# A change to a kernel

A Trainium2 kernel in raw Bass. Each change is traced through the code before it is run; then its result is given, and at the end why.

## The inputs

From the reference program:

~~~python
kernel_name = 'mk_seq_postln_d1_jaxref_r8_00c926'
~~~

The reference program's inputs, by name, type and shape:

~~~text
L0_attn_src: float32 [4, 1024, 128]
L0_attn_ln1_g: float32 [128]
L0_attn_ln1_b: float32 [128]
L0_attn_ln2_g: float32 [128]
L0_attn_ln2_b: float32 [128]
L0_attn_W1: float32 [128, 512]
L0_attn_b1: float32 [512]
L0_attn_W2: float32 [512, 128]
L0_attn_b2: float32 [128]
L0_ffn_w_q: float32 [128, 2048]
L0_ffn_bn_gamma: float32 [2048]
L0_ffn_bn_beta: float32 [2048]
L0_ffn_keys: float32 [8, 32, 2, 128]
L0_ffn_down_embed: float32 [1024, 128]
L0_ffn_up_embed: float32 [1024, 128]
~~~

## The kernel

This version passes the check below. Parts that the changes do not touch are left out, as marked.

~~~python
import itertools
from contextlib import ExitStack
import concourse.bass as bass
from concourse import mybir
ALU = mybir.AluOpType
ACT = mybir.ActivationFunctionType
AX_X = mybir.AxisListType.X
F32 = mybir.dt.float32
BF16 = mybir.dt.bfloat16
F16 = mybir.dt.float16
P = 128
HEADS = 16
DH = 8
W = 32
WIN = 3 * W
GROUPS = 4
BLOCKS = P // W
VW = DH + 1
FF = 512
FC = FF // P
PK_HEADS = 8
KEYS = 32
TOPK = 8
EXPERTS = KEYS * KEYS
EC = EXPERTS // P
PH = 2 * PK_HEADS
EPS = 1e-5
TERMS = 4
CANDS = 28
GROUP = KEYS // 4
QB = 3
Q_SPLIT = (slice(0, 3 * QB), slice(3 * QB, PH))
MASKED = -1e30
SLACK = 2.0 ** -21
TABLES = "natural_log_exp_and_others"
def attention_and_product_keys(nc, x, x_wrapped, xT_wrapped, ln1_g, ln1_b, ln2_g, ln2_b, w1, b1, w2, b2, w_q, w_qT,
                               gamma, beta, keysT, downT, up, out):
    tokens = x.shape[0]
    NT = tokens // P
    NQ = NT // 4
    PAIRS = NT // 2
    T = xT_wrapped.shape[1]
    ROWS = 100
    PLACES = ((0, 0), (64, 12))
    KEY_COLS = 2 * P + 2 * W
    PART = HEADS * KEY_COLS
    CHUNKS = ((0, 2), (2, 4), (4, 8), (8, 12), (12, 16))
    COLS = [slice(2 * P * lo, 2 * P * (hi - 1) + KEY_COLS) for lo, hi in CHUNKS]
    WIDTH = [cols.stop - cols.start for cols in COLS]
    with ExitStack() as ctx:
        def sb(name, shape, dt=F32):
            return ctx.enter_context(nc.sbuf_tensor(name, shape, dt))
        def sem(name):
            return ctx.enter_context(nc.semaphore(name))
        def two(name, shape, dt=F32):
            return [sb(f"{name}{p}", shape, dt) for p in range(2)]
        def two_sems(name):
            return [sem(f"{name}{p}") for p in range(2)]
        ps = ctx.enter_context(nc.psum_tensor("ps", [P, 8, 512], F32))
        terms = nc.dram_tensor("terms", (PAIRS, 5 * DH, PART), BF16, kind="Internal").ap()
        ident = sb("ident", [P, P])
        ident_bf = sb("ident_bf", [P, P], BF16)
        ones = sb("ones", [P, P])
        zeros = sb("zeros", [P, P + 1], BF16)
# ... lines 65 to 67 left out
        band = sb("band", [W, WIN])
        mask = sb("mask", [P, 5 * BLOCKS * WIN], BF16)
        ln1_g_col = sb("ln1_g_col", [P, 1])
        ln1_b_col = sb("ln1_b_col", [P, 1])
# ... lines 72 to 94 left out
        TILE_KEYS = P + 2 * W
# ... lines 96 to 106 left out
        SCORES = GROUPS * BLOCKS * WIN
        PADDED = GROUPS * BLOCKS * P
# ... lines 109 to 163 left out
        def halves(flat):
            return [flat[:, p * EXPERTS:(p + 1) * EXPERTS] for p in range(2)]
# ... lines 166 to 243 left out
        w_sim_done = sem("w_sim_done")
        c_step = sem("c_step")
        w_sim_copied = sem("w_sim_copied")
        blocks_zeroed = sem("blocks_zeroed")
# ... lines 248 to 280 left out
        N_WEIGHTS = 15
        block = ctx.enter_context(nc.Block())
        def need(eng, s, n):
            if not isinstance(n, int) or n > 0:
                eng.wait_ge(s, n)
        def hold(eng):
            eng.sem_inc(seq, 1)
        def over_pairs(eng, n, body):
            body(0, True, False)
            with eng.Fori(1, n - 1) as i:
                body(i, False, False)
            body(n - 1, False, True)
        def bcast(ap, dim, n):
            wide = ap.unsqueeze(dim)
            return wide.broadcast_to([n if d == dim else size for d, size in enumerate(wide.shape)])
        def stretch(ap, n):
            return ap.broadcast_to(list(ap.shape[:-1]) + [n])
        def have(t):
            return not isinstance(t, int) or 0 <= t < NT
        def over_tiles(eng, body):
            for i in (-1, 0, 1):
                body(i)
            with eng.Fori(2, PAIRS - 2) as i:
                body(i)
            for i in (PAIRS - 2, PAIRS - 1, PAIRS):
                body(i)
        def tok(t, n=P):
            return bass.ds(t * P, n)
        @block.sync
        def _(sp):
            for c in range(5):
                sp.dma_start(x_f32[c], xT_wrapped[:, COLS[c]]).then_inc(x_f32_in[c], 16)
            def load_weights():
                row = lambda v: v.rearrange("(a d) -> a d", a=1).broadcast_to([P, P])
                col = lambda v: v.rearrange("(d a) -> d a", a=1)
                return iter((
                    (ln1_g_col[:], col(ln1_g)), (ln1_b_col[:], col(ln1_b)), (ln2_g_all[:], row(ln2_g)),
                    (ln2_b_all[:], row(ln2_b)), (b2_col[:], col(b2)),
                    (b1_col[:], b1), (w1_sb[:], w1), (w2_sb[:], w2.rearrange("(c p) d -> p c d", p=P)),
                    (wq_sb[:], w_q), (wqT_sb[:], w_qT), (keysT_sb[:], keysT), (gamma_sb[:], gamma), (beta_sb[:], beta),
                    (downT_sb[:], downT), (up_sb[:], up),
                ))
            def keep_terms(c):
                sp.wait_ge(x_split, c + 1)
                for i in range(*CHUNKS[c]):
                    src = x_terms[c][:, :, 2 * P * (i - CHUNKS[c][0]):2 * P * (i - CHUNKS[c][0]) + KEY_COLS]
                    for at, n in ((0, 3), (3, 2)):
                        dst = terms[i, DH * at:DH * (at + n)].rearrange("(a c) (h t) -> (c h) a t", a=n, t=KEY_COLS)
                        sp.dma_start(dst, src[:, 0:n]).then_inc(terms_out[c], 16)
            def rows(i):
                u = i % 2
                for flat, step in ((q_flat[u], 0), (k_flat[u], DH)):
                    for place, first in PLACES:
                        at = terms[i, first:first + 1]
                        sp.dma_start(flat[place:place + 36], bass.AP(at.tensor, at.offset, [[PART, 12], [step * PART, 3],
                                                                                            [1, PART]])
                                     ).then_inc(rows_in[u], 16)
            def x_load(t, p, n=2):
                need(sp, mid_ready, t - 1)
                at = x_wrapped[bass.ds(t * P, P), :]
                sp.dma_start(x_tile[p][:, 0:n], bass.AP(at.tensor, at.offset, [[P, P], [2 * W * P, n], [1, P]])
                             ).then_inc(x_in[p], 16)
            weights = load_weights()
# ... lines 344 to 368 left out
            def b2_loads(i, first, last):
                for q in range(2):
                    n = 2 * i + q
                    need(sp, xlnb_ready, n - 1)
                    sp.dma_start(x4[q][:], x[bass.ds(n * 512, 512), :].rearrange("(a p) d -> p a d", p=P)
                                 ).then_inc(x4_in[q], 16)
            over_pairs(sp, NQ // 2, b2_loads)
            sp.wait_ge(x3T_copied, NQ)
            sp.wait_ge(blocks_zeroed, NQ)
            def x_columns(t, p):
                need(sp, sim_done, t - 1)
                hold(sp)
                sp.dma_start(xT_tile[p][:], xT[:, tok(t)]).then_inc(xT_in[p], 16)
            def fill_blocks(t, p):
                sp.wait_ge(rightT_done, t + 1)
                hold(sp)
                need(sp, outer_done, 2 * (t - 1))
                hold(sp)
                for q in range(4):
                    rows = slice(32 * q, 32 * q + 32)
                    sp.dma_start(blocks_flat[p][rows, q], rightT_flat[p][rows]).then_inc(blocks_in[p], 16)
            def store(t, p):
                sp.wait_ge(out_ready, t + 1)
                hold(sp)
                sp.dma_start(out[tok(t), :], out_tile[p][:]).then_inc(stored[p], 16)
            x_columns(0, 0)
            def d_dma(i):
                for p in range(2):
                    t, o = 2 * i + p, 1 - p
                    if have(t + 3):
                        x_columns(t + 3, o)
                    if have(t - 3):
                        store(t - 3, o)
                    if have(t):
                        fill_blocks(t, p)
# ... lines 404 to 408 left out
        def _(pool):
# ... lines 410 to 433 left out
            def heads_of(flat):
                return flat.rearrange("p (h d) -> p h d", d=DH)
            def edge_values(t, i, p):
                pool.wait_ge(x_in[p], 16 * (i + 1))
                need(pool, pv_done, GROUPS * (t - 1))
                hold(pool)
                nc.gpsimd.tensor_copy(v_edge[p][:, :, 0:DH], heads_of(x_tile[p][:, 0])).then_inc(edge_ready, 1)
            def mid_values(t, p):
                pool.wait_ge(edge_ready, t + 1)
                need(pool, r1_done, t - 1)
                hold(pool)
                nc.gpsimd.tensor_copy(v_mid[p][:, :, 0:DH], heads_of(x_tile[p][:, 1])).then_inc(mid_ready, 1)
            def copy_rows(t, j, k):
                p, u = k % 2, k // 2
                if p == 0:
                    pool.wait_ge(rows_in[u], 64 * (j + 1))
                need(pool, scores_done, GROUPS * (t - 1))
                hold(pool)
                at = p * (P // 2)
                nc.gpsimd.tensor_copy(q_words[p], q_pairs[u][:, :, at + W // 2:at + W // 2 + P // 2]).then_inc(rows_ready, 1)
                nc.gpsimd.tensor_copy(k_words[p], k_pairs[u][:, :, at:at + TILE_KEYS // 2]).then_inc(rows_ready, 1)
            def b1_operands(j, first, last):
                for k in range(4):
                    t, i, p = 4 * j + k, 2 * j + k // 2, k % 2
                    edge_values(t + 1, i + p, 1 - p)
                    if not (last and k > 0):
                        copy_rows(t + 3, j + (k + 3) // 4, (k + 3) % 4)
                    if not (last and k == 3):
                        mid_values(t + 1, 1 - p)
            copy_rows(0, 0, 0)
# ... lines 464 to 466 left out
            copy_rows(2, 0, 2)
            over_pairs(pool, NQ, b1_operands)
            pool.wait_ge(weights_in, 16 * N_WEIGHTS)
            def rsqrt(k, lo, hi):
                pool.wait_ge(var_done, k + 1)
                hold(pool)
                nc.gpsimd.tensor_tensor(rstd[:, 4 * lo:4 * hi], var_eps[:, 4 * lo:4 * hi], minus_half[:, 4 * lo:4 * hi],
                                        ALU.pow).then_inc(rstd_done, 1)
            def ln3_shifts(n, k):
                pool.wait_ge(rstd_done, k + 1)
                hold(pool)
                nc.gpsimd.tensor_tensor(ln3_shift[:], minus_mean[:], rstd[:, 8:12], ALU.mult).then_inc(shift3_ready, 1)
            def x_and_bias(n, i, q):
                pool.wait_ge(x4_in[q], 16 * (i + 1))
                need(pool, r3_done, n - 1)
                hold(pool)
                nc.gpsimd.tensor_tensor(x_lnb[q][:], x4[q][:], bcast(ln2_b_all[:], 1, 4), ALU.add
                                        ).then_inc(xlnb_ready, 1)
# ... lines 485 to 487 left out
            def b2_pool(i, first, last):
                for q in range(2):
                    n = 2 * i + q
                    rsqrt(2 * n + 1, 2 if last else 1, 2 if first and q == 0 else 3)
                    if not (first and q == 0):
                        ln3_shifts(n - 1, 2 * n + 1)
                    rsqrt(2 * n + 2, 0, 1)
                    if not (last and q == 1):
                        x_and_bias(n + 1, i + q, 1 - q)
                    nc.gpsimd.tensor_copy(arena[:, bass.ds(n * EXPERTS, EXPERTS)].rearrange("p (a d) -> p a d", d=P),
                                          bcast(zeros[:, 0:P], 1, EC)).then_inc(blocks_zeroed, 1)
            over_pairs(pool, NQ // 2, b2_pool)
            rsqrt(2 * NQ + 1, 2, 3)
            ln3_shifts(NQ - 1, 2 * NQ + 1)
            for part, ks in enumerate(Q_SPLIT):
                pool.wait_ge(q_var_done, part + 1)
# ... lines 504 to 514 left out
                nc.gpsimd.tensor_copy(limits[p][:, :, 2:5:2].rearrange("p h a -> p a h"),
                                      top_rel[:, :, 1].rearrange("p (a h) -> p a h", a=2))
                nc.gpsimd.tensor_copy(limits[p][:, :, 7:10:2], stretch(top_rel[:, 0:PK_HEADS, 1:2], 2))
                nc.gpsimd.tensor_tensor(cand[:, :, 0:16].rearrange("p h (a b) -> p h a b", a=2),
                                        bcast(xs[:, :, 0:2], 3, TOPK), bcast(ys, 2, 2), ALU.add)
                nc.gpsimd.tensor_tensor(cand[:, :, 16:CANDS].rearrange("p h (a b) -> p h a b", b=2),
                                        bcast(xs[:, :, 2:TOPK], 3, 2), bcast(ys[:, :, 0:2], 2, TOPK - 2), ALU.add
                                        ).then_inc(cand_ready, 1)
            def thresholds(t, p):
                pool.wait_ge(best_done, t + 1)
                hold(pool)
                theta = limits[p][:, :, 6:7]
                nc.gpsimd.tensor_scalar(theta, best[p][:, :, TOPK - 1:TOPK], 1.0 + SLACK, -SLACK, ALU.mult, ALU.add
                                        ).then_inc(theta_done, 1)
                pool.wait_ge(theta_done, t + 1)
                hold(pool)
                nc.gpsimd.tensor_tensor(limits[p][:, :, 5:9:3], stretch(theta, 2), limits[p][:, :, 2:5:2], ALU.subtract
                                        ).then_inc(limits_done, 1)
            def scale_right(t, p):
                pool.wait_ge(rz_done, t + 1)
                pool.wait_ge(relexp_done, t + 1)
                hold(pool)
                ey = rel_exp[p][:, PK_HEADS:PH, :]
                nc.gpsimd.tensor_tensor(ey, ey, bcast(rz[p][:], 2, KEYS), ALU.mult).then_inc(scaled, 1)
                pool.wait_ge(scaled, t + 1)
                pool.wait_ge(masked, 2 * t + 1)
                hold(pool)
                nc.gpsimd.tensor_tensor(right[p], right[p], bcast(ey.rearrange("p h j -> p j h"), 3, TERMS), ALU.mult
                                        ).then_inc(right_ready, 1)
            def classes(t, p):
                pool.wait_ge(masked, 2 * t + 2)
                hold(pool)
                nc.gpsimd.tensor_tensor(left[p][:, :, :, 0:TERMS - 1], left[p][:, :, :, 0:TERMS - 1],
                                        left[p][:, :, :, 1:TERMS], ALU.subtract).then_inc(classes_done, 1)
            def scale_left(t, p):
                pool.wait_ge(classes_done, t + 1)
                hold(pool)
                ex = rel_exp[p][:, 0:PK_HEADS, :].rearrange("p h i -> p i h")
                nc.gpsimd.tensor_tensor(left[p][:, :, :, 0:TERMS - 1], left[p][:, :, :, 0:TERMS - 1],
                                        bcast(ex, 3, TERMS - 1), ALU.mult).then_inc(left_ready, 1)
            def last_scale(t):
                pool.wait_ge(d_var, t + 1)
                hold(pool)
                nc.gpsimd.tensor_tensor(rstd4[:], var4[:], minus_half[:, 0:1], ALU.pow).then_inc(rstd_step, 1)
                pool.wait_ge(rstd_step, t + 1)
                hold(pool)
                nc.gpsimd.tensor_scalar(shift4[:], mom4[:, 0:1], rstd4[:], -1.0, ALU.mult, ALU.mult).then_inc(d_rstd, 1)
            def d_pool(i):
                for p in range(2):
                    t, o = 2 * i + p, 1 - p
                    if have(t):
                        scale_right(t, p)
                    if have(t + 1):
                        tops(t + 1, o)
                    if have(t):
                        classes(t, p)
                    if have(t + 1):
                        thresholds(t + 1, o)
                    if have(t):
                        scale_left(t, p)
                    if have(t - 2):
                        last_scale(t - 2)
            over_tiles(pool, d_pool)
        @block.tensor
        def _(pe):
            pe.wait_ge(ident_ready, 2)
            pe.wait_ge(consts_ready, 3)
            pe.wait_ge(band_ready, 2)
            nc.tensor.matmul(ps[:, 2, 0:WIN], spread4[:], band[:], start=True, stop=True).then_inc(band_spread, 1)
            pe.wait_ge(mask_ready, 3)
            def scores(t, i, p, half):
                groups = (2 * half, 2 * half + 1)
                mask_at = bass.ds((i % 4 + p) * (BLOCKS * WIN), BLOCKS * WIN)
                if half == 0:
                    pe.wait_ge(rows_ready, 2 * (t + 1))
                need(pe, shift_done, 2 * (t - 1) + half + 1)
                for b in range(BLOCKS):
                    for g in groups:
                        for h in range(4):
                            mm = nc.tensor.matmul(ps[32 * h:32 * h + 32, g, b * WIN:(b + 1) * WIN],
                                                  q_rows[p][:, 4 * g + h, b * W:(b + 1) * W],
                                                  k_rows[p][:, 4 * g + h, b * W:b * W + WIN],
                                                  start=b == 0, stop=False,
                                                  skip_group_check=True)
                def edges_of(columns):
                    return columns.rearrange("p (b s c) -> p b s c", s=3, c=W)[:, :, 0:3:2]
                for g in groups:
                    nc.tensor.matmul(edges_of(ps[:, g, 0:BLOCKS * WIN]), ident_bf[:], edges_of(mask[:, mask_at]),
                                     start=False, stop=True, skip_group_check=True).then_inc(scores_done, 1)
            def probs_transpose(t, p, half):
                pe.wait_ge(exp_done, 2 * t + half + 1)
                if half == 0:
                    need(pe, r1_done, t - 1)
                for g in (2 * half, 2 * half + 1):
                    need(pe, pt_copied, GROUPS * t + g - 1)
                    for b in range(BLOCKS):
                        mm = nc.tensor.transpose(ps[:, 4 + g % 2, b * P:(b + 1) * P],
                                                 probs[p][:, g * BLOCKS + b, :], ident[:])
                    mm.then_inc(pt_done, 1)
            def values(t, p, half):
                if half == 0:
                    pe.wait_ge(mid_ready, t + 1)
                    pe.wait_ge(edge_ready, t + 2)
                values_of = [v_edge[p], v_mid[p], v_mid[p], v_edge[1 - p]]
                need(pe, norm_done, 2 * (t - 1) + half + 1)
                for g in (2 * half, 2 * half + 1):
                    pe.wait_ge(pt_copied, GROUPS * t + g + 1)
                    for b in range(BLOCKS):
                        k = (g % 2) * BLOCKS + b
                        for h in range(4):
                            mm = nc.tensor.matmul(ps[32 * h:32 * h + 32, 6 + half, k * VW:(k + 1) * VW],
                                                  probsT[g][:, b, 32 * h:32 * h + 32], values_of[b][:, 4 * g + h, :],
                                                  start=True, stop=True)
                    mm.then_inc(pv_done, 1)
            def attn_out(t, p, copied):
                pe.wait_ge(norm_done, 2 * t + 2)
                pe.wait_ge(pt_copied, copied)
                for h in range(4):
                    for b in range(BLOCKS):
                        place = ps[32 * b:32 * b + 32, 4, 0:P].rearrange("p (g h d) -> p h g d", g=GROUPS, h=4)
                        mm = nc.tensor.matmul(place[:, h], ident[:, 32 * h:32 * h + 32], heads_out[p][:, :, b, :],
                                              start=True, stop=True)
                mm.then_inc(attn_done, 1)
            def b1_pe(i, first, last):
                for p in range(2):
                    t = 2 * i + p
                    following = (t + 1, i + p, 1 - p)
                    more = not (last and p == 1)
                    if more:
                        scores(*following, 0)
                    probs_transpose(t, p, 0)
                    if more:
                        scores(*following, 1)
                    probs_transpose(t, p, 1)
                    values(t, p, 0)
                    if not (first and p == 0):
                        attn_out(t - 1, 1 - p, GROUPS * t + 3)
                    values(t, p, 1)
            for half in range(2):
                scores(0, 0, 0, half)
            over_pairs(pe, PAIRS, b1_pe)
            def y1_transpose(n, q):
                pe.wait_ge(y1_done, n + 1)
                need(pe, x1T_b2_done, n)
                for a in range(4):
                    mm = nc.tensor.transpose(ps[:, 0, a * P:(a + 1) * P], y1[q][:, a, :], ident[:])
                mm.then_inc(x1T_done, 1)
            def hidden_products(n):
                pe.wait_ge(x1T_copied, n + 1)
                for c in range(FC):
                    need(pe, relu_done, FC * n + c - 1)
                    nc.tensor.matmul(ps[:, 1 + c % 2, :], w1_sb[:, c * P:(c + 1) * P], x1T[:], start=True, stop=True
                                     ).then_inc(ff1_done, 1)
            def output_products(n, q):
                pe.wait_ge(x1T_b2_done, n + 1)
                need(pe, r2_normed, n - 1)
                for a in range(4):
                    nc.tensor.matmul(ps[:, 3 + 3 * q, a * P:(a + 1) * P], x1T_b2[:, a * P:(a + 1) * P], ident[:],
                                     start=(a == 0), stop=False, skip_group_check=True)
                pe.wait_ge(relu_done, FC * (n + 1))
                for a in range(4):
                    for c in range(FC):
                        mm = nc.tensor.matmul(ps[:, 3 + 3 * q, a * P:(a + 1) * P], hidT[:, c, a * P:(a + 1) * P],
                                              w2_sb[:, c, :], start=False, stop=(c == FC - 1), skip_group_check=True)
                mm.then_inc(ff2_done, 1)
            pe.wait_ge(weights_in, 16 * N_WEIGHTS)
            pe.wait_ge(shift_done, 2 * NT)
            y1_transpose(0, 0)
            hidden_products(0)
            attn_out(NT - 1, 1, GROUPS * NT)
            output_products(0, 0)
            pe.wait_ge(r1_done, NT)
            nc.tensor.matmul(ps[:, 5, 0:P + 1], ident_bf[:], zeros[:], start=True, stop=False,
                             skip_group_check=True)
            def gram_products(n, q):
                pe.wait_ge(x3_done, n + 1)
                for a in range(4):
                    mm = nc.tensor.matmul(ps[:, 5, 0:P + 1], x3[q][:, a, 0:P], x3[q][:, a, :], start=False, stop=True,
                                          skip_group_check=True)
                mm.then_inc(gram_done, 1)
            def x3_transpose(n, q):
                need(pe, x3T_copied, n)
                for a in range(4):
                    mm = nc.tensor.transpose(ps[:, 4, a * P:(a + 1) * P], x3[q][:, a, 0:P], ident[:])
                mm.then_inc(x3T_done, 1)
            def b2_pe(i, first, last):
                for q in range(2):
                    n = 2 * i + q
                    more = not (last and q == 1)
                    if more:
                        y1_transpose(n + 1, 1 - q)
                    if not first:
                        gram_products(n - 2, q)
                    if more:
                        hidden_products(n + 1)
                    if not first:
                        x3_transpose(n - 2, q)
                    if more:
                        output_products(n + 1, 1 - q)
            over_pairs(pe, NQ // 2, b2_pe)
            for q in range(2):
                gram_products(NQ - 2 + q, q)
                x3_transpose(NQ - 2 + q, q)
            pe.wait_ge(moment_ready, 1)
            for k in range(PH):
                if k == 4 * QB:
                    pe.wait_ge(x3T_copied, NQ)
                mm = nc.tensor.matmul(ps[:, k // QB, (k % QB) * (P + 1):(k % QB + 1) * (P + 1)],
                                      wq_sb[:, k * P:(k + 1) * P], second_moment[:], start=True, stop=True)
                if k % QB == QB - 1 or k == PH - 1:
                    mm.then_inc(z_banks, 1)
            for part, ks in enumerate(Q_SPLIT):
                pe.wait_ge(keys_ready, part + 1)
                nc.tensor.matmul(ps[:, 7 * part, ks.start * KEYS:ks.stop * KEYS], ones[:],
                                 keys_shifted[:, ks].rearrange("p a k -> p (a k)"), start=True, stop=True
                                 ).then_inc(c_row_done, 1)
                for k in range(ks.start, ks.stop):
                    for g in range(4):
                        mm = nc.tensor.matmul(ps[32 * g:32 * g + 32, 6, k * KEYS:(k + 1) * KEYS],
                                              wqT_sb[:, k, 32 * g:32 * g + 32], keys_scaled[:, k, :],
                                              start=True, stop=True)
            mm.then_inc(w_sim_done, 1)
            pe.wait_ge(c_step, 10)
            pe.wait_ge(w_sim_copied, 1)
            def similarities(t, p, i):
                pe.wait_ge(xT_in[p], 16 * (i + 1))
                need(pe, masked, 2 * (t - 1))
                nc.tensor.matmul(ps[:, p, :], xT_tile[p][:], w_sim, start=True, stop=False, skip_group_check=True)
                nc.tensor.matmul(ps[:, p, :], row_heads[:], c_rows[:], start=False, stop=True, skip_group_check=True
                                 ).then_inc(sim_done, 1)
            def outer(t, p, i):
                pe.wait_ge(leftT_done, t + 1)
                pe.wait_ge(blocks_in[p], 64 * (i + 1))
                for half in range(2):
                    need(pe, gated_done, 2 * (t - 1) + half + 1)
                    slots = ps[:, 2 + half, :].rearrange("p (j k q c s) -> p k c q j s", j=EC // 2, k=4, q=4, s=2)
                    for k in range(4):
                        for c in range(4):
                            r = 4 * (4 * half + k) + c
                            for g in range(4):
                                mm = nc.tensor.matmul(slots[32 * g:32 * g + 32, k, c], leftT[p][:, r // 2, r % 2, :],
                                                      blocks_of[p][:, :, r // 2, r % 2, GROUP * g:GROUP * (g + 1)],
                                                      start=True, stop=True)
                    mm.then_inc(outer_done, 1)
            def down(t):
                for half in range(2):
                    need(pe, gelu_done, 2 * (t - 1) + half + 1)
                    for c in range(4 * half, 4 * half + 4):
                        mm = nc.tensor.matmul(ps[:, 4 + half, (c % 4) * P:(c % 4 + 1) * P],
                                              downT_sb[:, c * P:(c + 1) * P],
                                              xT[:, tok(t)].rearrange("p (q r k) -> p r q k", q=4, k=4),
                                              start=True, stop=True)
                    mm.then_inc(down_done, 1)
            def up_projection(t, p):
                need(pe, out_ready, t - 1)
                nc.tensor.matmul(ps[:, 6 + p, 0:P], ident[:], kept[:, tok(t)], start=True, stop=False)
                pe.wait_ge(gated_done, 2 * t + 2)
                pairs = gated[p].rearrange("p (c k z) -> p c z k", c=EC // 2, z=2)
                for c in range(EC):
                    mm = nc.tensor.matmul(ps[:, 6 + p, 0:P], pairs[:, c // 2, c % 2], up_sb[:, c, :], start=False,
                                          stop=(c == EC - 1))
                mm.then_inc(up_done, 1)
            def d_pe(i):
                for p in range(2):
                    t, o = 2 * i + p, 1 - p
                    if have(t - 1):
                        up_projection(t - 1, o)
                    if have(t + 2):
                        similarities(t + 2, p, i + 1)
                    if have(t + 1):
                        down(t + 1)
                    if have(t):
                        outer(t, p, i)
            over_tiles(pe, d_pe)
        @block.scalar
        def _(a):
            def copy(out_ap, in_ap):
                return nc.scalar.activation(out_ap, in_ap, ACT.Copy)
            for c in range(5):
                a.wait_ge(x_f32_in[c], 16)
                copy(x_terms[c][:, 0], x_f32[c]).then_inc(x_high, 1)
                a.wait_ge(x_rest, c + 1)
                copy(x_terms[c][:, 1], x_f32[c]).then_inc(x_mid, 1)
            def exps(t, p):
                for half in range(2):
                    a.wait_ge(shift_done, 2 * t + half + 1)
                    need(a, pt_done, GROUPS * (t - 2) + 2 * half + 2)
                    s = slice(4 * half, 4 * half + 4)
                    nc.scalar.activation(windows[p][:, s, :], shifted[p][:, s, :], ACT.Exp).then_inc(exp_done, 1)
            def probs_copy(t):
                for g in range(GROUPS):
                    a.wait_ge(pt_done, GROUPS * t + g + 1)
                    need(a, pv_done, GROUPS * (t - 1) + g + 1)
                    copy(probsT[g][:].rearrange("p b i -> p (b i)"), ps[:, 4 + g % 2, :]).then_inc(pt_copied, 1)
            def stage(n, q):
                a.wait_ge(r1_done, 4 * n + 4)
                need(a, y1_done, n - 1)
                copy(r1[q].rearrange("p a d -> p (a d)"), kept[:, bass.ds(n * 512, 512)]).then_inc(r1_staged, 1)
            a.wait_ge(probs_cleared, 2)
            exps(0, 0)
            def b1_act(i, first, last):
                if last:
                    stage(0, 0)
                    stage(1, 1)
                for p in range(2):
                    probs_copy(2 * i + p)
                    if not (last and p == 1):
                        exps(2 * i + p + 1, 1 - p)
            over_pairs(a, PAIRS, b1_act)
            a.wait_ge(weights_in, 16 * N_WEIGHTS)
            def hidden(n):
                a.wait_ge(x1T_done, n + 1)
                need(a, ff1_done, FC * n)
                nc.scalar.activation(x1T[:], ps[:, 0, :], ACT.Identity, bias=ln1_b_col[:], scale=ln1_g_col[:]
                                     ).then_inc(x1T_copied, 1)
                nc.scalar.activation(x1T_b2[:], ps[:, 0, :], ACT.Identity, bias=out_bias[:], scale=ln1_g_col[:]
                                     ).then_inc(x1T_b2_done, 1)
                need(a, ff2_done, n)
                for c in range(FC):
                    a.wait_ge(ff1_done, FC * n + c + 1)
                    nc.scalar.activation(hidT[:, c, :], ps[:, 1 + c % 2, :], ACT.Relu, bias=b1_col[:, c:c + 1]
                                         ).then_inc(relu_done, 1)
            def normalise3(n, q):
                a.wait_ge(shift3_ready, n + 1)
                need(a, gram_done, n - 1)
                need(a, x3T_done, n - 1)
                need(a, x3_kept, n - 1)
                for s in range(4):
                    last = nc.scalar.activation(x3[q][:, s, 0:P], r3[:, s, :], ACT.Identity, bias=ln3_shift[:, s:s + 1],
                                                scale=rstd[:, 8 + s:9 + s])
                last.then_inc(x3_done, 1)
                a.wait_ge(x3_done, n + 1)
                copy(kept[:, bass.ds(n * 512, 512)].rearrange("p (a d) -> p a d", a=4), x3[q][:, :, 0:P]
                     ).then_inc(x3_kept, 1)
            def x3T_copy(n):
                a.wait_ge(x3T_done, n + 1)
                for k in range(4):
                    last = copy(xT[:, bass.ds(n * 512 + k * P, P)].rearrange("p (q r c) -> p r q c", q=4, c=4),
                                ps[:, 4, k * P:(k + 1) * P].rearrange("p (r q c) -> p r q c", q=4, c=4))
                last.then_inc(x3T_copied, 1)
            a.wait_ge(bias_summed, 1)
            hidden(0)
            def b2_act(i, first, last):
                for q in range(2):
                    n = 2 * i + q
                    if not last:
                        stage(n + 2, q)
                    if not (last and q == 1):
                        hidden(n + 1)
                    if not first:
                        x3T_copy(n - 2)
                    if not (first and q == 0):
                        normalise3(n - 1, 1 - q)
            over_pairs(a, NQ // 2, b2_act)
            x3T_copy(NQ - 2)
            normalise3(NQ - 1, 1)
            x3T_copy(NQ - 1)
            def gelus(t, p):
                need(a, gated_done, 2 * (t - 1))
                for half in range(2):
                    a.wait_ge(down_done, 2 * t + half + 1)
                    nc.scalar.activation(
                        act[p][:, half * 512:(half + 1) * 512].rearrange("p (j k s) -> p j s k", j=2, s=2),
                        ps[:, 4 + half, :].rearrange("p (j s k) -> p j s k", j=2, s=2), ACT.Gelu_apprx_tanh
                    ).then_inc(gelu_done, 1)
            def best_exps(t, p):
                a.wait_ge(best_done, t + 1)
                nc.scalar.activation(best_exp[p][:], best[p][:], ACT.Exp).then_inc(bestexp_done, 1)
            def rel_exps(t, p):
                a.wait_ge(rel_done, t + 1)
                need(a, left_ready, t - 1)
                nc.scalar.activation(rel_exp[p].rearrange("p a k -> p (a k)"), ps[:, p, :], ACT.Exp
                                     ).then_inc(relexp_done, 1)
            def last_norm(t, p, i):
                a.wait_ge(d_rstd, t + 1)
                need(a, stored[p], 16 * i)
                nc.scalar.activation(out_tile[p][:], ps[:, 6 + p, 0:P], ACT.Identity, bias=shift4[:], scale=rstd4[:]
                                     ).then_inc(out_ready, 1)
            a.wait_ge(w_sim_done, 1)
            copy(w_sim, ps[:, 6, :]).then_inc(w_sim_copied, 1)
            a.preload_act_table_set(TABLES)
            def d_act(i):
                for p in range(2):
                    t, o = 2 * i + p, 1 - p
                    if have(t + 1):
                        rel_exps(t + 1, o)
                        best_exps(t + 1, o)
                    if have(t - 2):
                        last_norm(t - 2, p, i - 1)
                    if have(t + 1):
                        gelus(t + 1, o)
                        a.preload_act_table_set(TABLES)
            over_tiles(a, d_act)
        @block.vector
        def _(v):
            V = nc.vector
            v.wait_ge(ident_ready, 2)
            V.tensor_reduce(fold4[:], ident[:].rearrange("p (q c) -> p c q", q=4), AX_X, ALU.add).then_inc(consts_ready, 1)
            V.tensor_copy(spread4[:].rearrange("p (q c) -> p q c", q=4), bcast(ident[0:W, 0:W], 1, 4)
                          ).then_inc(consts_ready, 1)
            V.tensor_copy(ident_bf[:], ident[:]).then_inc(consts_ready, 1)
            v.wait_ge(consts_ready, 3)
            V.tensor_copy(row_heads[:], stretch(fold4[:, 0:1], P))
            def split_x(c):
                v.wait_ge(x_high, c + 1)
                V.tensor_tensor(x_f32[c], x_f32[c], x_terms[c][:, 0], ALU.subtract).then_inc(x_rest, 1)
                v.wait_ge(x_mid, c + 1)
                V.tensor_tensor(x_terms[c][:, 2], x_f32[c], x_terms[c][:, 1], ALU.subtract).then_inc(x_split, 1)
            split_x(0)
            v.wait_ge(band_spread, 1)
            m = mask[:].rearrange("p (b c) -> p b c", c=WIN)
            V.tensor_copy(m, bcast(ps[:, 2, 0:WIN], 1, 5 * BLOCKS)).then_inc(mask_ready, 1)
            v.wait_ge(mask_ready, 1)
            V.memset(m[:, 0, 0:W], MASKED).then_inc(mask_ready, 1)
            V.memset(m[:, 5 * BLOCKS - 1, 2 * W:WIN], MASKED).then_inc(mask_ready, 1)
            def shift(t, p, half):
                at = 8 * half
                sc = ps[:, 2 * half:2 * half + 2, 0:BLOCKS * WIN].rearrange("p a (b c) -> p a b c", c=WIN)
                mx = row_max[p][:, at:at + 8]
                v.wait_ge(scores_done, GROUPS * t + 2 * half + 2)
                V.tensor_reduce(mx.rearrange("p (a b) -> p a b", a=2), sc, AX_X, ALU.max).then_inc(max_done, 1)
                v.wait_ge(max_done, 2 * t + half + 1)
                need(v, exp_done, 2 * (t - 2) + half + 1)
                V.tensor_tensor(shifted[p][:, at // 2:at // 2 + 4, :].rearrange("p (a u) (w c) -> p a (u w) c", a=2, w=2), sc,
                                bcast(mx.rearrange("p (a b) -> p a b", a=2), 3, WIN), ALU.subtract
                                ).then_inc(shift_done, 1)
            def normalise(t, p, half):
                pv = ps[:, 6 + half, 0:8 * VW].rearrange("p (k c) -> p k c", c=VW)
                n = 2 * t + half
                v.wait_ge(pv_done, GROUPS * t + 2 * half + 2)
                V.reciprocal(rdenom[half][:], pv[:, :, DH]).then_inc(norm_step, 1)
                v.wait_ge(norm_step, n + 1)
                if half == 0:
                    need(v, attn_done, t - 1)
                V.tensor_tensor(heads_out[p][:, 2 * half:2 * half + 2].rearrange("p g b d -> p (g b) d"), pv[:, :, 0:DH],
                                bcast(rdenom[half][:], 2, DH), ALU.mult).then_inc(norm_done, 1)
            def residual(t, p):
                v.wait_ge(attn_done, t + 1)
                v.wait_ge(mid_ready, t + 1)
                V.tensor_tensor(kept[:, tok(t)].rearrange("p (h d) -> p h d", d=DH),
                                ps[:, 4, 0:P].rearrange("p (h d) -> p h d", d=DH), v_mid[p][:, :, 0:DH], ALU.add
                                ).then_inc(r1_done, 1)
            for c in range(1, 5):
                split_x(c)
            shift(0, 0, 0)
            shift(0, 0, 1)
            def ln_stats(norm, src):
                for a in range(4):
                    last = V.bn_stats(stats[:, 4 * norm + a, :], src[:, a, :])
                return last
            def ln_moments(k, lo, hi, ln3=None):
                v.wait_ge(stat_step, 2 * k + 1)
                hold(v)
                for j in range(4 * lo, 4 * hi):
                    last = V.bn_aggr(moments[:, j, :], stats[:, j, :])
                last.then_inc(stat_step, 1)
                v.wait_ge(stat_step, 2 * k + 2)
                if ln3 is not None:
                    need(v, shift3_ready, ln3)
                    V.tensor_scalar(minus_mean[:], moments[:, 8:12, 0], -1.0, None, ALU.mult)
                V.tensor_scalar(var_eps[:, 4 * lo:4 * hi], moments[:, 4 * lo:4 * hi, 1], EPS, None, ALU.add
                                ).then_inc(var_done, 1)
            def ln_apply(norm, src, dst, done):
                for a in range(4):
                    j = 4 * norm + a
                    last = V.tensor_scalar(dst[:, a, :], src[:, a, :], moments[:, j, 0:1], rstd[:, j:j + 1],
                                           ALU.subtract, ALU.mult)
                last.then_inc(done, 1)
            def ln1_stats(n, q, place=1):
                v.wait_ge(r1_staged, n + 1)
                return ln_stats(place, r1[q])
            def ln1_apply(n, q, place=1):
                need(v, x1T_done, n - 1)
                ln_apply(place, r1[q], y1[q], y1_done)
            def ln2_stats(n, q):
                v.wait_ge(ff2_done, n + 1)
                return ln_stats(0, ps[:, 3 + 3 * q, :].rearrange("p (a d) -> p a d", a=4))
            def ln2_apply(n, q):
                ln_apply(0, ps[:, 3 + 3 * q, :].rearrange("p (a d) -> p a d", a=4), r2, r2_normed)
                v.wait_ge(r2_normed, n + 1)
                V.tensor_tensor(r2, r2, bcast(ln2_g_all[:], 1, 4), ALU.mult).then_inc(r2_scaled, 1)
                v.wait_ge(r2_scaled, n + 1)
                v.wait_ge(xlnb_ready, n + 1)
                need(v, x3_done, n)
                V.tensor_tensor(r3, r2, x_lnb[q][:], ALU.add).then_inc(r3_done, 1)
            def ln3_stats(n):
                v.wait_ge(r3_done, n + 1)
                return ln_stats(2, r3)
            def b1_dve(i, first, last):
# ... lines 1004 to 1009 left out
                for p in range(2):
                    t = 2 * i + p
                    if not (last and p == 1):
                        shift(t + 1, 1 - p, 0)
                        shift(t + 1, 1 - p, 1)
                    if not (first and p == 0):
                        residual(t - 1, 1 - p)
                    normalise(t, p, 0)
                    normalise(t, p, 1)
                    if last and p == 0:
                        v.wait_ge(rstd_done, 1)
                        ln1_apply(0, 0)
# ... lines 1022 to 1024 left out
            def b2_dve(i, first, last):
                for q in range(2):
                    n = 2 * i + q
                    with_ln3 = not (first and q == 0)
                    if with_ln3:
                        step = ln3_stats(n - 1)
# ... lines 1031 to 1040 left out
                    ln2_apply(n, q)
            over_pairs(v, NQ // 2, b2_dve)
            ln3_stats(NQ - 1).then_inc(stat_step, 1)
            ln_moments(2 * NQ + 1, 2, 3, NQ - 1)
            v.wait_ge(gram_done, NQ)
            V.tensor_scalar(second_moment[:], ps[:, 5, 0:P + 1], 1.0 / tokens, None, ALU.mult).then_inc(moment_ready, 1)
            def q_moments(b):
                n = min(QB, PH - QB * b)
                v.wait_ge(z_banks, b + 1)
                z3 = ps[:, b, 0:n * (P + 1)].rearrange("p (k c) -> p k c", c=P + 1)
                V.tensor_copy(q_mean[:, QB * b:QB * b + n], z3[:, :, P])
                V.tensor_tensor(prod[:, QB * b:QB * b + n, :], z3[:, :, 0:P], wqT_sb[:, QB * b:QB * b + n, :], ALU.mult
                                ).then_inc(prod_done, 1)
            def q_sums(b):
                n = min(QB, PH - QB * b)
                v.wait_ge(prod_done, b + 1)
                return V.tensor_reduce(q_var[:, QB * b:QB * b + n], prod[:, QB * b:QB * b + n, :], AX_X, ALU.add)
            def q_variance(part):
                ks = Q_SPLIT[part]
                V.tensor_tensor(q_mean2[:, ks], q_mean[:, ks], q_mean[:, ks], ALU.mult).then_inc(q_step, 1)
                v.wait_ge(q_step, 3 * part + 2)
                V.tensor_tensor(q_var[:, ks], q_var[:, ks], q_mean2[:, ks], ALU.subtract).then_inc(q_step, 1)
                v.wait_ge(q_step, 3 * part + 3)
                V.tensor_scalar(q_var[:, ks], q_var[:, ks], 0.0, EPS, ALU.max, ALU.add).then_inc(q_var_done, 1)
            def scale_keys(part):
                ks = Q_SPLIT[part]
                v.wait_ge(q_rstd_done, part + 1)
                V.tensor_tensor(q_scale[:, ks], q_rstd[:, ks], gamma_sb[:, ks], ALU.mult).then_inc(q_step, 1)
                v.wait_ge(q_step, 6 + 3 * part + 1)
                V.tensor_tensor(q_shift[:, ks], q_mean[:, ks], q_scale[:, ks], ALU.mult).then_inc(q_step, 1)
                v.wait_ge(q_step, 6 + 3 * part + 2)
                V.tensor_tensor(q_shift[:, ks], beta_sb[:, ks], q_shift[:, ks], ALU.subtract).then_inc(q_step, 1)
                V.tensor_tensor(keys_scaled[:, ks], keysT_sb[:, ks], bcast(q_scale[:, ks], 2, KEYS), ALU.mult)
                v.wait_ge(q_step, 6 + 3 * part + 3)
                V.tensor_tensor(keys_shifted[:, ks], keysT_sb[:, ks], bcast(q_shift[:, ks], 2, KEYS), ALU.mult
                                ).then_inc(keys_ready, 1)
# ... lines 1077 to 1083 left out
            def split_constants(part):
                cols = slice(Q_SPLIT[part].start * KEYS, Q_SPLIT[part].stop * KEYS)
                c_rest = rel_exp[0].rearrange("p a k -> p (a k)")
                v.wait_ge(c_row_done, part + 1)
                V.tensor_copy(c_rows[:, cols], ps[:, 7 * part, cols]).then_inc(c_step, 1)
                v.wait_ge(c_step, 5 * part + 1)
                V.tensor_tensor(c_rest[:, cols], ps[:, 7 * part, cols], c_rows[:, cols], ALU.subtract).then_inc(c_step, 1)
                v.wait_ge(c_step, 5 * part + 2)
                V.tensor_copy(c_rows[2 * W:3 * W, cols], c_rest[2 * W:3 * W, cols]).then_inc(c_step, 1)
                V.tensor_copy(c_rows[W:2 * W, cols], c_rest[W:2 * W, cols])
                V.memset(c_rows[3 * W:P, cols], 0.0)
                v.wait_ge(c_step, 5 * part + 3)
                V.tensor_tensor(c_rest[2 * W:3 * W, cols], c_rest[2 * W:3 * W, cols], c_rows[2 * W:3 * W, cols],
                                ALU.subtract).then_inc(c_step, 1)
                v.wait_ge(c_step, 5 * part + 4)
                V.tensor_copy(c_rows[2 * W:3 * W, cols], c_rest[2 * W:3 * W, cols]).then_inc(c_step, 1)
            for part in range(2):
                scale_keys(part)
            for part in range(2):
                split_constants(part)
            def top_keys(t, p):
                v.wait_ge(sim_done, t + 1)
                need(v, cand_ready, t - 1)
                hold(v)
                for k in range(PH):
                    last = V.max(top[p][:, k, :], ps[:, p, k * KEYS:(k + 1) * KEYS])
                last.then_inc(top_done, 1)
                v.wait_ge(top_done, t + 1)
                sims = ps[:, p, :].rearrange("p (a k) -> p a k", a=PH)
                V.tensor_tensor(sims, sims, stretch(top[p][:, :, 0:1], KEYS), ALU.subtract).then_inc(rel_done, 1)
            def top_pairs(t, p):
                v.wait_ge(cand_ready, t + 1)
                hold(v)
                for h in range(PK_HEADS):
                    last = V.max(best[p][:, h, :], cand[:, h, :])
                last.then_inc(best_done, 1)
            def edges(t, p):
                v.wait_ge(limits_done, t + 1)
                V.tensor_reduce(limits[p][:, :, 0:2], limits[p][:, :, 6:10].rearrange("p h (a e) -> p h a e", e=2), AX_X,
                                ALU.min).then_inc(edges_done, 1)
            def normaliser(t, p):
                v.wait_ge(bestexp_done, t + 1)
                V.tensor_reduce(z[:], best_exp[p][:], AX_X, ALU.add).then_inc(z_done, 1)
                v.wait_ge(z_done, t + 1)
                need(v, scaled, t - 1)
                V.reciprocal(rz[p][:], z[:]).then_inc(rz_done, 1)
            def masks(t, p):
                sims = ps[:, p, :].rearrange("p (a h k) -> p a k h", a=2, h=PK_HEADS)
                v.wait_ge(relexp_done, t + 1)
                V.tensor_tensor(right[p], bcast(sims[:, 1], 3, TERMS), bcast(limits[p][:, :, 3:7], 1, KEYS), ALU.is_ge
                                ).then_inc(masked, 1)
                v.wait_ge(edges_done, t + 1)
                V.tensor_tensor(left[p], bcast(sims[:, 0], 3, TERMS), bcast(limits[p][:, :, 0:4], 1, KEYS), ALU.is_ge
                                ).then_inc(masked, 1)
            def turn_right(t, p, i):
                v.wait_ge(right_ready, t + 1)
                need(v, blocks_in[p], 64 * i)
                V.transpose(rightT[p].rearrange("p r s j -> p j r s"), right[p].rearrange("p j h l -> p j (h l)")
                            ).then_inc(rightT_done, 1)
            def turn_left(t, p):
                v.wait_ge(left_ready, t + 1)
                need(v, outer_done, 2 * (t - 1))
                V.transpose(leftT[p].rearrange("p r s i -> p i r s"), left[p].rearrange("p i h l -> p i (h l)")
                            ).then_inc(leftT_done, 1)
            def gate(t, p):
                v.wait_ge(gelu_done, 2 * t + 2)
                need(v, up_done, t - 1)
                out4, act4 = (b.rearrange("p (j a x) -> p j a x", j=EC // 2, a=2) for b in (gated[p], act[p]))
                for half in range(2):
                    v.wait_ge(outer_done, 2 * t + half + 1)
                    V.tensor_tensor(out4[:, :, half], ps[:, 2 + half, :].rearrange("p (j x) -> p j x", j=EC // 2),
                                    act4[:, :, half], ALU.mult).then_inc(gated_done, 1)
            def last_moments(t, p):
                v.wait_ge(up_done, t + 1)
                V.bn_stats(stats4[:], ps[:, 6 + p, 0:P]).then_inc(d_step, 1)
                v.wait_ge(d_step, 2 * t + 1)
                need(v, out_ready, t)
                hold(v)
                V.bn_aggr(mom4[:], stats4[:]).then_inc(d_step, 1)
                v.wait_ge(d_step, 2 * t + 2)
                V.tensor_scalar(var4[:], mom4[:, 1:2], EPS, None, ALU.add).then_inc(d_var, 1)
            v.wait_ge(x3_kept, NQ)
            def d_dve(i):
                for p in range(2):
# ... lines 1168 to 1185 left out
_OUT = ((4, 1024, 128), "float32")
def kernel(**inputs):
# ... lines 1188 to 1208 left out
    args = [nc.dram_tensor(k, v.shape, mybir.dt.from_np(v.dtype), kind="ExternalInput").ap() for k, v in arrays.items()]
    out = nc.dram_tensor("out", (4096, 128), F32, kind="ExternalOutput").ap()
# ... lines 1211 to 1214 left out
~~~

## The check

Each version is built for the chip and then run in the instruction-level simulator with its race detector on. The run must end, and the outputs must be finite and agree with the reference within bounds. A version can fail by a data race, a semaphore race, a deadlock, NaN or inf, wrong values, a read of memory that it has not written, or a refusal by the build. The simulator fills memory that was never written with NaN and refuses most reads of bytes that still belong to an earlier tile. The race detector takes semaphore waits and drains, with what follows from them, as order. Queue order serves between TensorE's matmuls and transposes, except in the row-tile case below; on another engine it does not order a compute instruction's write after an earlier compute instruction's read, whatever the distance. It also counts as data races, when nothing orders them, two engines on one PSUM bank and 32-partition quadrant, reads included; two matmuls from different row tiles of one tiling mode into one bank and quadrant; and two Pool instructions in which different Q7 cores both read or both write the same 16 partitions, the cores being counted from each operand's start partition. A wait on an engine's compute instruction covers its earlier compute instructions. Most reads of SBUF or PSUM bytes last written under another tensor's name are refused, padding included.

## Change 1, to the kernel above

~~~diff
--- before.py
+++ after.py
@@ -712,9 +712,15 @@
                     if more:
                         output_products(n + 1, 1 - q)
             over_pairs(pe, NQ // 2, b2_pe)
-            for q in range(2):
-                gram_products(NQ - 2 + q, q)
-                x3_transpose(NQ - 2 + q, q)
+            def spare_products(n):
+                for _ in range(n):
+                    nc.tensor.matmul(ps[:, 7, :], ident_bf[:], mask[:, 0:512], start=True, stop=True)
+            spare_products(4)
+            gram_products(NQ - 2, 0)
+            x3_transpose(NQ - 2, 0)
+            spare_products(8)
+            gram_products(NQ - 1, 1)
+            x3_transpose(NQ - 1, 1)
             pe.wait_ge(moment_ready, 1)
             for k in range(PH):
                 if k == 4 * QB:
@@ -723,6 +729,7 @@
                                       wq_sb[:, k * P:(k + 1) * P], second_moment[:], start=True, stop=True)
                 if k % QB == QB - 1 or k == PH - 1:
                     mm.then_inc(z_banks, 1)
+            spare_products(9)
             for part, ks in enumerate(Q_SPLIT):
                 pe.wait_ge(keys_ready, part + 1)
                 nc.tensor.matmul(ps[:, 7 * part, ks.start * KEYS:ks.stop * KEYS], ones[:],
@@ -734,6 +741,8 @@
                                               wqT_sb[:, k, 32 * g:32 * g + 32], keys_scaled[:, k, :],
                                               start=True, stop=True)
             mm.then_inc(w_sim_done, 1)
+            pe.wait_ge(c_step, 7)
+            spare_products(3)
             pe.wait_ge(c_step, 10)
             pe.wait_ge(w_sim_copied, 1)
             def similarities(t, p, i):
@@ -783,6 +792,8 @@
                         similarities(t + 2, p, i + 1)
                     if have(t + 1):
                         down(t + 1)
+                    if isinstance(t, int) and t in (-1, 0):
+                        spare_products(8)
                     if have(t):
                         outer(t, p, i)
             over_tiles(pe, d_pe)
~~~

### Trace

1. The hunks, in order.
- Hunk 1: defines `spare_products(n)`, n matmuls `ps[:, 7, :] = ident_bf.T @ mask[:, 0:512]` with `start=True, stop=True` and no increment. It unrolls the gram/transpose tail, with 4 spares before `gram_products(NQ - 2, 0)` and 8 before `gram_products(NQ - 1, 1)`. PSUM bank 7, all four quadrants.
- Hunk 2: 9 spares after the `second_moment` matmuls, before the `Q_SPLIT` loop. Bank 7.
- Hunk 3: `pe.wait_ge(c_step, 7)` and 3 spares after the `w_sim_done` increment. Bank 7, semaphore `c_step`.
- Hunk 4: 8 spares in `d_pe` after `down(t + 1)` for integer t of -1 and 0. Bank 7.

The functions b1_dve, b2_dve, d_dve, kernel and tops are partly left out, and nothing is assumed about their hidden lines.

2. Operands. `ident_bf` is [128, 128] BF16 and `mask` is BF16 with 5·4·96 = 1920 columns, so 0:512 lies inside it. The output is 128 × 512 fp32, exactly one 2 KiB bank, the limit that the Trainium skill "PSUM — Partial Sum Buffer" gives for one matmul. `ident_bf` is written by `V.tensor_copy(ident_bf[:], ident[:])` and covered by `pe.wait_ge(consts_ready, 3)`. All of `mask` is written through `m` by the copy and two memsets, covered by `pe.wait_ge(mask_ready, 3)`. No printed line writes either again. The values are 0, the band entries or -1e30, all finite against an identity.

3. Hunk 1, removed block. With NQ = 4096/128/4 = 8, the old loop issued gram(6, 0), x3_transpose(6, 0), gram(7, 1), x3_transpose(7, 1). The new lines issue the same four calls in that order, so their waits on `x3_done` and `x3T_copied` survive unchanged.

4. Hunk 1, bank 7. Is a phase B1 reader still on bank 7? `values` writes bank `6 + half`, and `normalise(t, p, 1)` reads it, then increments `norm_done`. The last such read, t = 31, brings `norm_done` to 64. `attn_out(NT - 1, 1, ...)` runs `pe.wait_ge(norm_done, 2 * t + 2)` = 64 well before the spares. In B2 the printed banks are 0, 1, 2, 3, 4, 5 and 6 (`3 + 3 * q`). The open gram group sits in bank 5; a `start=True` matmul clears written-bits only in its own bank, so the accumulation with `start=False` in bank 5 keeps adding.

5. Hunk 2. The z matmuls use banks `k // QB` = 0..5 for k = 0..15, and `q_moments` reads those banks, never 7. The 9 spares write bank 7, and the next writer is part 1's `ps[:, 7 * part, 288:512]` matmul with `start=True`, issued later on TensorE. The Trainium skill "TensorE: Matmul & The Clock Gate" states that matmuls start and finish in program order, and both use full 128-row operands at partition 0, so no row tiles differ. Columns 288:512 are overwritten with the constants before `c_row_done` reaches 2; columns 0:288 keep mask values that `split_constants(1)` never addresses.

6. Hunk 3. Can the 3 spares overwrite bank 7 while `split_constants(1)` reads it? Each part increments `c_step` five times. Part 0 gives 1..5 and reads bank 0. Part 1: `V.tensor_copy(c_rows[:, cols], ps[:, 7 * part, cols])` gives 6, `V.tensor_tensor(c_rest[:, cols], ps[:, 7 * part, cols], ...)` gives 7, and 8, 9, 10 touch only `c_rows` and `c_rest` in SBUF. The value 7 marks the completion of the last read of bank 7, so `pe.wait_ge(c_step, 7)` orders the spares after both reads. The total 10 matches the existing `pe.wait_ge(c_step, 10)`.

7. The new wait as a semaphore matter. Every printed `c_step` increment comes from VectorE, one each, and VectorE itself waits on 7 (`5 * part + 2`) before issuing the instruction that gives 8, so only one increment can meet the value. Deadlock? Increment 7 needs `c_row_done` = 2, which TensorE issues before the wait. ScalarE meanwhile copies `ps[:, 6, :]` into `w_sim`, a different bank from the spares.

8. Hunk 4, trips by hand. PAIRS = 16, static i = -1, 0, 1, then a loop over 2..13, then 14, 15, 16.
- i = -1, p = 0: t = -2, similarities(0) only, no spares.
- i = -1, p = 1: t = -1, similarities(1) into bank 1, down(0), 8 spares.
- i = 0, p = 0: t = 0, no up_projection since have(-1) is false, similarities(2), down(1), 8 spares, outer(0).
- i = 0, p = 1: t = 1, up_projection(0, o = 0) writes bank 6.
- i = 1, p = 0: t = 2, up_projection(1, o = 1), the first phase D write of bank 7 after the spares.
- A middle trip, i = 7: t is a loop value, `isinstance(t, int)` is false and short-circuits the membership test, so nothing is added.
- Last trips: t = 28..33, outside (-1, 0).

9. Does a phase D reader meet those 16 spares? Bank 7 is read by `last_moments(1, 1)` after `v.wait_ge(up_done, t + 1)` = 2 and by `last_norm(1, 1, ...)` after `d_rstd` = 2, which follows from `d_var` and so from `up_done`. That increment is attached to up_projection(1)'s last matmul, issued after the spares, and a wait on it covers TensorE's earlier instructions. Earlier readers are closed by `c_step` 10. The other engines at that time work on banks 0, 1 (similarities), 4, 5 (gelus) and 2, 3 (gate).

10. Values in up_projection(1). Its first matmul has `start=True` over 128 partitions and columns 0:128, which clears bank 7's bits in all quadrants and overwrites; the following `start=False` matmuls add onto `kept`. The -1e30 leftovers in columns 128:512 lie outside `ps[:, 6 + p, 0:P]`, the only range the two readers take.

11. Accumulation groups around the spares. Each spare opens and closes its own group. The previous bank 7 writers, `values` and the constants matmul, carry `stop=True`, so no group is open there when a spare starts. No increment moved: every `mm.then_inc` still binds to its own loop's matmul, because `spare_products` assigns no `mm`. SBUF and PSUM allocations are unchanged; 40 matmuls are added.

12. Weighing. All new writes land in bank 7, in windows where the printed readers are either finished by a wait or gated behind a later TensorE increment. The riskiest access is hunk 3's overwrite of the part 1 constants, closed by `pe.wait_ge(c_step, 7)`, which is exactly the increment of the second and last read. Next is hunk 1 against `normalise(31, 1, 1)`, closed by the `norm_done` wait of 64 in `attn_out`. No result depends on the spare outputs. The version is expected to build, run to the end without a race and give the same outputs.

Verdict before the run: it passes the check (chance of passing: 88 in 100).

### Result

The version passed the check. It also gave the right result on a Trainium2 chip.

## Why change 1 passed

A near version failed with a data race:

~~~text
PsumBankConflict: PSUM bank conflict (core 0): PE WRITE(ps) and the earlier DVE READ(ps) both use PSUM bank 7, partitions 0-31, and nothing orders them: the earlier instruction is DVE instruction #648 and engine PE is only synchronized with DVE instructions through #647.
Prior Instruction I-5847 : DVE TensorTensor wait:S[c_step]>=6 out=[dt.float32@tile_rows_set+2848:[[5120, 128], [1, 224]]] in=[dt.float32@ps_set+3872:[[4096, 128], [1, 224]], dt.bfloat16@c_rows_set+288:[[512, 128], [1, 224]]] op=AluOpType.subtract  update:S[c_step]++1
[cut]
~~~

From that version to this one:

~~~diff
--- before.py
+++ after.py
@@ -742,5 +742,5 @@
                                               start=True, stop=True)
             mm.then_inc(w_sim_done, 1)
-            pe.wait_ge(c_step, 6)
+            pe.wait_ge(c_step, 7)
             spare_products(3)
             pe.wait_ge(c_step, 10)
~~~

The added `spare_products` matmuls write all of PSUM bank 7 and carry no increment, so they are safe only where every other engine is off that bank. The tightest place is the three spares after the `w_sim_done` increment: `split_constants(1)` reads `ps[:, 7 * part, cols]` twice on VectorE. Part 0 takes `c_step` to 5, the `tensor_copy` into `c_rows` gives 6, and the subtract into `c_rest` gives 7.

The deciding rule comes from the message and agrees with the Trainium skill "PSUM — Partial Sum Buffer": two engines on one bank and quadrant must be ordered by a semaphore, whichever columns they touch. `pe.wait_ge(c_step, 7)` is met by the completion of the second and last read.

The near version waited for 6, which covers only the copy. Its message names I-5847, the subtract that waits on `c_step` >= 6, reads 224 PSUM elements at offset 3872 = 7·512 + 288, and itself increments `c_step`. TensorE was synchronized through #647 only, one short of #648. The PE write is not printed; it is likely the first of the three spares, which follow the changed wait. No chip run of the near version is shown; by the skill page such an overlap raises a collision error and can corrupt the read.

The trace in hindsight. The forecast was right. Step 6 decided it: it counted five `c_step` increments per part and found 7 to be the subtract, the last read of bank 7. The near version's message confirms that count, since a wait on 6 left exactly that subtract unordered. Step 4's claim that trip t = 31 brings `norm_done` to 64, and step 9's readers of bank 7 in phase D, rest partly on the left-out lines of `b1_dve` and `d_dve`; the pass with the race detector on settles that those windows are ordered in the simulator, and the chip run gave the right result.

To carry over. When filler matmuls are added onto a PSUM bank that another engine reads, count that engine's increments one by one and check that the wait value belongs to its last read of the bank before the fillers or to a later compute instruction of that engine, not to the first.
